# A change to a kernel

A Trainium2 kernel in raw Bass. Each change is traced through the code before it is run; then its result is given, and at the end why.

## The inputs

The reference program's inputs, by name, type and shape:

~~~text
L0_attn_x: float32 [16, 512, 128]
L0_attn_gate_w: float32 [8, 128]
L0_attn_q_w: float32 [128, 128]
L0_attn_k_w: float32 [8, 128, 128]
L0_attn_v_w: float32 [8, 128, 128]
L0_attn_fmq1_w: float32 [16, 16]
L0_attn_fmq2_w: float32 [16, 16]
L0_attn_fmk1_w: float32 [16, 16]
L0_attn_fmk2_w: float32 [16, 16]
L0_attn_norm_w: float32 [16]
L0_attn_o_w: float32 [128, 128]
L0_ffn_lin0_w: float32 [128, 128]
L0_ffn_lin0_b: float32 [128]
L0_ffn_swi1_w1: float32 [128, 128]
L0_ffn_swi1_b1: float32 [128]
L0_ffn_swi1_w2: float32 [128, 128]
L0_ffn_swi1_b2: float32 [128]
L0_ffn_gate_w: float32 [8, 128]
L0_ffn_exp_w1: float32 [8, 128, 128]
L0_ffn_exp_w3: float32 [8, 128, 128]
L0_ffn_exp_w2: float32 [8, 128, 128]
L0_ffn_sh_w1: float32 [128, 256]
L0_ffn_sh_w3: float32 [128, 256]
L0_ffn_sh_w2: float32 [256, 128]
L0_ffn_lin1_w: float32 [128, 128]
L0_ffn_lin1_b: float32 [128]
L0_ffn_swi2_w1: float32 [128, 128]
L0_ffn_swi2_b1: float32 [128]
L0_ffn_swi2_w2: float32 [128, 128]
L0_ffn_swi2_b2: float32 [128]
L0_c: float32 [16, 128]
L0_wmod: float32 [128, 768]
~~~

## The kernel

This version passes the check below. Parts that the changes do not touch are left out, as marked.

~~~python
from contextlib import ExitStack
import concourse.bass as bass
from concourse import mybir
ALU = mybir.AluOpType
ACT = mybir.ActivationFunctionType
AX = mybir.AxisListType
F32 = mybir.dt.float32
F32R = mybir.dt.float32r
BF16 = mybir.dt.bfloat16
U32 = mybir.dt.uint32
I32 = mybir.dt.int32
P = 128
D = 128
NB = 16
S = 512
NT = S // P
TILES = NB * NT
E = 8
TOPA = 2
TOPF = 4
CAP = 256
H = 8
DK = 16
ROW = 2 * D
KV = 3 * P
SUPER = (4, 4, 4, 4)
BLOCKS = tuple(-(-(NT * TOPA * n + E - 1) // 4) * 4 for n in SUPER)
NS = len(SUPER)
B0 = tuple(sum(SUPER[:s]) for s in range(NS + 1))
C0 = tuple(sum(BLOCKS[:s]) for s in range(NS + 1))
NBK = C0[NS]
# ... lines 32 to 42 left out
def adaln_block(nc, x, gate_wT, q_w, k_w, v_wT, fmT, norm_c, o_wT, lin0, lin0_b, s1w1, s1b1, s1w2, s1b2, fgateT,
                ew1, ew3, ew2, shw1, shw3, shw2, lin1, lin1_b, s2w1, s2b1, s2w2, s2b2, cT, wmod, out):
    ctx = ExitStack()
    with ctx:
        def sb(name, shape, dt=F32):
            return ctx.enter_context(nc.sbuf_tensor(name, shape, dt))
        def sem(name):
            return ctx.enter_context(nc.semaphore(name))
# ... lines 51 to 53 left out
        bank = [ctx.enter_context(nc.psum_tensor(f"bank{i}", [P, 512], F32)) for i in range(4)]
        wide = ctx.enter_context(nc.psum_tensor("wide", [P, 4, 512], F32))
# ... lines 56 to 58 left out
        hq = sb("hq", [P, TILES, ROW])
        ident = sb("ident", [P, P])
        identb = sb("identb", [P, P], BF16)
        headm = sb("headm", [P, P])
# ... lines 63 to 90 left out
        slot = ph.enter_context(nc.sbuf_tensor("slot", [P, NBK], F32))
        first = ph.enter_context(nc.sbuf_tensor("first", [P, NBK], F32))
        steps128 = ph.enter_context(nc.sbuf_tensor("steps128", [P, NT * max(SUPER)], F32))
        before = ph.enter_context(nc.sbuf_tensor("before", [P, E, E], F32))
        tri = ph.enter_context(nc.sbuf_tensor("tri", [P, P], BF16))
        ones = ph.enter_context(nc.sbuf_tensor("ones", [P, P], BF16))
# ... lines 97 to 103 left out
        q_raw = ph.enter_context(nc.sbuf_tensor("q_raw", [P, P], F32))
        fm = ph.enter_context(nc.sbuf_tensor("fm", [P, 4, P], F32))
        cT_s = ph.enter_context(nc.sbuf_tensor("cT_s", [P, NB], F32))
        wmod_s = ph.enter_context(nc.sbuf_tensor("wmod_s", [P, 6 * P], F32))
        normc = ph.enter_context(nc.sbuf_tensor("normc", [P, 1], F32))
        sgn = ph.enter_context(nc.sbuf_tensor("sgn", [P, NB], F32))
        xh = ph.enter_context(nc.sbuf_tensor("xh", [P, 2, NT, D], F32))
        hT = ph.enter_context(nc.sbuf_tensor("hT", [P, 2, S], F32))
        q1s = ph.enter_context(nc.sbuf_tensor("q1s", [P, 2, S], F32))
        qT = ph.enter_context(nc.sbuf_tensor("qT", [P, 2, S], F32))
        tw = [ph.enter_context(nc.sbuf_tensor(f"tw{i}", [P, TILES, E], F32)) for i in range(4)]
        ta = [ph.enter_context(nc.sbuf_tensor(f"ta{i}", [P, TILES], F32)) for i in range(3)]
# ... lines 116 to 169 left out
        s_scat = [sem(f"rows_scattered{s}") for s in range(NS)]
        def scatter(pool, t, k):
            s = sum(t >= NT * b for b in B0[1:])
            pool.indirect_dma_start(hs[s], bass.IndirectOffsetOnAxis(idxs[:, t, k:k + 1], 0), hq[:, t, :], None,
                                    bounds_check=BLOCKS[s] * P - 1, oob_is_err=False).then_inc(s_scat[s], 16)
# ... lines 175 to 196 left out
        with nc.Block() as block:
            @block.sync
            def _(sp):
# ... lines 200 to 208 left out
                def zero_rows(s):
                    zr = BLOCKS[s] * ROW // ZW
                    sp.dma_start(hs[s].rearrange("(p r) w -> p (r w)", p=P)
                                 .rearrange("p (r w) -> p r w", w=ZW),
                                 zero[:, :, :].to_broadcast([P, zr, ZW])).then_inc(s_z[s], 16)
# ... lines 214 to 247 left out
            def _(pool):
                made = [0]
                def link(ins):
                    made[0] += 1
                    ins.then_inc(s_mask, 1)
                    pool.wait_ge(s_mask, made[0])
# ... lines 254 to 295 left out
                pool.wait_ge(s_hqh, NB)
                pool.wait_ge(s_hqq, NB)
# ... lines 298 to 302 left out
            def _(act):
# ... lines 304 to 315 left out
                def step(i, u, at):
# ... lines 317 to 320 left out
                    if at:
                        act.wait_ge(s_hb, i)
                        act.activation(hq[:, bass.ds((i - 1) * NT, NT), 0:D],
                                       bank[6][:, :].rearrange("p (i d) -> p i d", d=D), ACT.Copy).then_inc(s_hqh, 1)
# ... lines 325 to 328 left out
                    if at:
                        act.wait_ge(s_qb, i)
                        act.activation(hq[:, bass.ds((i - 1) * NT, NT), D:ROW],
                                       bank[7][:, :].rearrange("p (i d) -> p i d", d=D), ACT.Copy).then_inc(s_hqq, 1)
# ... lines 333 to 336 left out
                steps(act, step, split_weights, lambda: act.wait_ge(s_wl, 3))
# ... lines 338 to 342 left out
            def _(pe):
                pe.wait_ge(s_w0, 16 * NW0)
                pe.wait_ge(s_silu, 1)
                for j in range(6):
                    mm = pe.matmul(bank[7][:, j * NB:(j + 1) * NB], wmod_s[:, j * P:(j + 1) * P], cT_s[:, :],
                                   start=True, stop=True)
                mm.then_inc(s_mod, 1)
                pe.wait_ge(s_bd, 1)
                mm = pe.matmul(bank[6][:, 0:2 * P], q_raw[:, :], fm[:, 0:2, :].rearrange("p f c -> p (f c)"),
                               start=True, stop=True)
                mm.then_inc(s_fold, 1)
# ... lines 354 to 361 left out
                def step(i, u, at):
                    if at < NB:
                        pe.wait_ge(s_xh, i + 1)
                        past(pe, s_hT, i)
                        for k in range(NT):
                            mm = pe.transpose(bank[0][:, k * P:(k + 1) * P], xh[:, u, k, :], ident[:, :])
                        mm.then_inc(s_xT, 1)
                    if at:
                        past(pe, s_lg, i - 1)
                        for k in range(NT):
                            mm = pe.matmul(bank[1][:, k * E:(k + 1) * E], hT[:, 1 - u, k * P:(k + 1) * P], gA[:, :],
                                           start=True, stop=True)
                        mm.then_inc(s_lgp, 1)
                        past(pe, s_hqh, i - 1)
                        for k in range(NT):
                            mm = pe.transpose(bank[6][:, k * P:(k + 1) * P], hT[:, 1 - u, k * P:(k + 1) * P],
                                              ident[:, :])
                        mm.then_inc(s_hb, 1)
# ... lines 380 to 385 left out
                    if at:
                        pe.wait_ge(s_qf, i)
                        past(pe, s_hqq, i - 1)
                        for k in range(NT):
                            mm = pe.transpose(bank[7][:, k * P:(k + 1) * P], qT[:, 1 - u, k * P:(k + 1) * P],
                                              ident[:, :])
                        mm.then_inc(s_qb, 1)
                steps(pe, step)
                pe.wait_ge(s_hT, NB)
                for n, (s0, s1) in enumerate(PARTS):
                    pe.wait_ge(s_selb, n + 1)
                    for s in range(s0, s1):
# ... lines 398 to 402 left out
                        for d in range(nt):
                            mm = pe.matmul(bank[1][:, lo + d * E:hi], ones[:, :], flat[:, 0:(nt - d) * E],
                                           start=(d == 0), stop=(d == nt - 1), skip_group_check=True)
                    mm.then_inc(s_cnt, 1)
# ... lines 407 to 410 left out
            def _(dve):
                count = [0]
                def link(ins):
                    count[0] += 1
                    ins.then_inc(s_ch, 1)
                    dve.wait_ge(s_ch, count[0])
# ... lines 417 to 455 left out
                def step(i, u, at):
# ... lines 457 to 462 left out
                    if at < NB:
                        dve.wait_ge(s_q1, i + 1)
                        past(dve, s_qb, i - 1)
                        dve.scalar_tensor_tensor(out=qT[:, u, :], in0=bank[3 + 2 * u][:, :], scalar=DK ** -0.5,
                                                 in1=q1s[:, u, :], op0=ALU.mult, op1=ALU.mult).then_inc(s_qf, 1)
                normalise(0, 0)
                steps(dve, step)
                for par in range(2):
                    link(dve.tensor_reduce(parity[:, par:par + 1],
                                           headm[:, :].rearrange("p (h r) -> p h r", r=2 * DK)[:, :, par * DK],
                                           AX.X, ALU.add))
                dve.wait_ge(s_w1, 16 * NW1)
                link(dve.tensor_scalar(oT[:, :], oT[:, :], normc[:, 0:1], None, ALU.mult))
                dve.wait_ge(s_lg, NB)
                def route(n, s0, s1):
                    lo, hi = NT * B0[s0], NT * B0[s1]
                    tiles, size = slice(lo, hi), hi - lo
                    one, two, left, t, prod, pos = (v[:, tiles, :] for v in (tw[0], tw[1], tw[3], tw[2], selp, lg))
                    m, kept, row = (v[:, tiles] for v in ta)
                    pick(dve, link, pos, one, t, m)
                    link(dve.scalar_tensor_tensor(out=left, in0=one, scalar=LOW, in1=pos, op0=ALU.mult, op1=ALU.add))
                    pick(dve, link, left, two, t, m)
                    link(dve.tensor_reduce(m, pos, AX.X, ALU.max))
                    link(dve.tensor_tensor(t, pos, m.unsqueeze(2).to_broadcast([P, size, E]), ALU.subtract))
                    dve.sem_inc(s_e0, 1)
                    link(dve.tensor_tensor(left, one, two, ALU.add))
# ... lines 489 to 492 left out
                    link(dve.tensor_reduce(m, t, AX.X, ALU.add))
                    link(dve.reciprocal(kept, m))
                    link(dve.tensor_tensor(t, t, kept.unsqueeze(2).to_broadcast([P, size, E]), ALU.mult))
                    dve.wait_ge(s_cnt, n + 1)
                    columns = slice(lo * E, hi * E)
# ... lines 498 to 500 left out
                    for s in range(s0, s1):
                        nb, nk = SUPER[s], BLOCKS[s]
                        own = slice(NT * (B0[s] - B0[s0]), NT * (B0[s + 1] - B0[s0]))
                        cs = slice(C0[s], C0[s + 1])
# ... lines 505 to 508 left out
                        number = us[:, NT * nb - 1, :].unsqueeze(2).to_broadcast([P, E, NT * nb])
                        link(dve.tensor_tensor(counts[:, :, 0:NT * nb], number,
                                               steps128[:, 0:NT * nb].unsqueeze(1).to_broadcast([P, E, NT * nb]),
                                               ALU.is_gt))
                        link(dve.tensor_reduce(nblk[:, :], counts[:, :, 0:NT * nb], AX.X, ALU.add))
                        link(dve.tensor_tensor(shift[:, :, :], before[:, :, :],
                                               nblk[:, :].unsqueeze(1).to_broadcast([P, E, E]), ALU.mult))
                        link(dve.tensor_reduce(base[:, :], shift[:, :, :], AX.X, ALU.add))
                        link(dve.tensor_scalar(base[:, :], base[:, :], float(P), None, ALU.mult))
                        link(dve.tensor_tensor(ps, ps, base[:, :].unsqueeze(1).to_broadcast([P, NT * nb, E]), ALU.add))
                        se, sg, lm = segend[:, 0:nb, :], segbeg[:, 0:nb, :], limit[:, 0:nb, :]
                        link(dve.tensor_tensor(se, ub4[:, :, NT - 1, :],
                                               base[:, :].unsqueeze(1).to_broadcast([P, nb, E]), ALU.add))
                        link(dve.tensor_scalar(lm, se, -float(CAP), None, ALU.add))
                        link(dve.tensor_tensor(kb4, pb4, lm.unsqueeze(2).to_broadcast([P, nb, NT, E]), ALU.is_ge))
# ... lines 524 to 527 left out
                        sl = slot[:, cs].unsqueeze(2).to_broadcast([P, nk, nb * E])
                        wi = within[:, 0:nk, 0:nb * E]
                        link(dve.tensor_tensor(wi, sl, sg.rearrange("p b e -> p (b e)").unsqueeze(1)
                                               .to_broadcast([P, nk, nb * E]), ALU.is_ge))
                        link(dve.tensor_tensor(wi, wi, se.rearrange("p b e -> p (b e)").unsqueeze(1)
                                               .to_broadcast([P, nk, nb * E]), ALU.mult))
                        link(dve.tensor_reduce(ends[:, cs], wi, AX.X, ALU.max))
                        wx = within[:, 0:nk, 0:E - 1]
                        link(dve.tensor_tensor(wx, first[:, cs].unsqueeze(2).to_broadcast([P, nk, E - 1]),
                                               base[:, 1:E].unsqueeze(1).to_broadcast([P, nk, E - 1]), ALU.is_ge))
                        link(dve.tensor_reduce(which[:, cs], wx, AX.X, ALU.add))
                    dve.sem_inc(s_seg, 1)
                    for s, oh in enumerate((one, two)):
                        link(dve.tensor_tensor(prod, oh, pos, ALU.mult))
                        link(dve.tensor_reduce(row, prod, AX.X, ALU.add))
                        link(dve.tensor_copy(idxs[:, tiles, s], row))
                    dve.sem_inc(s_routed, 1)
                    for s, oh in enumerate((one, two)):
                        link(dve.tensor_tensor(prod, oh, t, ALU.mult))
                        link(dve.tensor_reduce(wslot[:, tiles, s], prod, AX.X, ALU.add))
                    cs = slice(C0[s0], C0[s1])
                    link(dve.tensor_scalar(which[:, cs], which[:, cs], float(KV), None, ALU.mult))
# ... lines 550 to 552 left out
                    link(dve.scalar_tensor_tensor(out=endrel[:, cs], in0=gap[:, cs], scalar=float(CAP),
                                                  in1=endrel[:, cs], op0=ALU.is_le, op1=ALU.mult))
                    link(dve.tensor_scalar(kmask[:, cs], endrel[:, cs], float(P), None, ALU.is_gt))
# ... lines 556 to 560 left out
                    link(dve.tensor_scalar(carry[:, cs], erel[:, cs], float(P), None, ALU.is_gt))
# ... lines 562 to 565 left out
        def kept(name, shape, dt=F32):
            return pp.enter_context(nc.sbuf_tensor(name, shape, dt))
        gst = kept("gst", [P, 2, NT * TOPA, D])
        NV = NT * H + NT
        var = kept("var", [P, NV])
        inv = kept("inv", [P, NV])
        tmp = kept("tmp", [P, NV])
        offset = kept("offset", [P, NT])
        jt = kept("jt", [P, S])
        jh = kept("jh", [P, S])
        jm = kept("jm", [P, S])
        js = kept("js", [P, S])
        bst = kept("bst", [P, NT, 6])
        mv = kept("mv", [P, NT, 2])
        RT = 4 * NT
        left, one, equal, picked, ex = (kept(f"choice{i}", [P, RT, E]) for i in range(5))
        top = kept("top", [P, RT])
        logit = kept("logit", [P, RT, E])
        wq = kept("wq", [P, 4, E, NT])
        wrow = kept("wrow", [E * NT, 4, P])
        h_all = hq[:, :, D:ROW]
# ... lines 587 to 591 left out
        s_cc = sem("combine_chain")
        s_on = sem("heads_normalised")
        s_onT = sem("heads_turned")
        s_onc = sem("heads_copied")
        s_y = sem("projected")
        s_yc = sem("gated")
        s_yT = sem("gated_turned")
# ... lines 599 to 604 stand in the diff
        s_fT = sem("ff_turned")
        s_fh = sem("ff_modulated")
        s_l0 = sem("ff_linear")
        s_l0c = sem("ff_linear_copied")
# ... lines 609 to 612 left out
        s_rl = sem("router_products")
        s_rlc = sem("router_copied")
        s_rk = sem("router_chain")
        s_x1 = sem("router_exponent")
# ... lines 617 to 623 stand in the diff
            b, rest = divmod(slot - step - J1[0], PERIOD)
            return b if rest == 0 and 0 <= b < batches else None
        def group(step, slot):
            b = at(step + 16, slot)
            return b // 4 if b is not None and b % 4 == 3 else None
        def halves_of(b):
            return gst[:, b % 2, :, :].rearrange("p (i s) d -> p i s d", s=TOPA)
        def post_pool(pool, slot):
            for k in range(NT * TOPA):
                b = at(k - GATHER, slot)
                if b is not None:
                    u, s = b % 2, sum(b >= x for x in B0[1:])
                    if k == 0:
                        for i in range(2):
                            pool.wait_ge(s_os[i], 16 * ((C0[s + 1] // 2 + 1 - i) // 2))
                        if b >= 2:
                            pool.wait_ge(s_onT, b - 1)
                    t = b * NT + k // TOPA
# ... lines 642 to 647 stand in the diff
                if b is not None:
                    act.wait_ge(s_g[b % 2], 16 * NT * TOPA * (b // 2 + 1))
                    for k in range(4 * half, 4 * half + 4):
                        ins = act.activation(gst[:, b % 2, k, :], gst[:, b % 2, k, :], ACT.Copy,
                                             scale=wslot[:, b * NT + k // TOPA, k % TOPA:k % TOPA + 1])
                    ins.then_inc(s_gw, 1)
            b = at(-8, slot)
            if b is not None:
# ... lines 656 to 658 left out
            if b is not None:
# ... lines 660 to 662 left out
            if b is not None:
# ... lines 664 to 666 left out
            if b is not None:
# ... lines 668 to 670 left out
                for i in range(NT):
                    ins = act.activation(js[:, i * D:(i + 1) * D], x_all[:, b * NT + i, :], ACT.Identity,
                                         bias=offset[:, i:i + 1], scale=inv[:, NT * H + i:NT * H + i + 1])
                ins.then_inc(s_fx, 1)
            b = at(9, slot)
            if b is not None:
# ... lines 677 to 680 left out
            if b is not None:
# ... lines 682 to 684 left out
            if b is not None:
# ... lines 686 to 688 left out
            if r is not None:
                act.wait_ge(s_rk, ROUTE * r + 2)
                act.activation(ex[:, :, :], ex[:, :, :], ACT.Exp).then_inc(s_x1, 1)
            r = group(12, slot)
            if r is not None:
# ... lines 694 to 698 left out
        def post_pe(pe, slot):
            def turn_job(src):
                for i in range(NT):
                    mm = pe.transpose(bank[3][:, i * P:(i + 1) * P], src[:, i, :], ident[:, :])
                return mm
            def by_tile(src):
                return src[:, :].rearrange("p (i d) -> p i d", d=D)
# ... lines 706 to 708 left out
            if b is not None:
                pe.wait_ge(s_on, b + 1)
# ... lines 711 to 714 left out
            if b is not None:
# ... lines 716 to 718 left out
            if b is not None:
# ... lines 720 to 722 left out
            if b is not None:
                pe.wait_ge(s_fx, b + 1)
# ... lines 725 to 731 left out
            if b is not None:
                pe.wait_ge(s_fh, b + 1)
                if b + 1 < NB:
# ... lines 735 to 737 left out
            if b is not None:
# ... lines 739 to 741 left out
            if b is not None:
# ... lines 743 to 745 left out
            if b is not None:
                pe.wait_ge(s_h2, b + 1)
                for i in range(NT):
                    mm = pe.matmul(bank[3][:, i * E:(i + 1) * E], h_all[:, b * NT + i, :], gF[:, :],
                                   start=True, stop=True)
                mm.then_inc(s_rl, 1)
            r = group(12, slot)
            if r is not None:
                pe.wait_ge(s_rk, ROUTE * (r + 1))
                pe.wait_ge(s_rlc, min(4 * r + 5, NB))
                for i in range(4):
                    mm = pe.transpose(bank[3][0:E * NT, i * P:(i + 1) * P],
                                      wq[:, i, :, :].rearrange("p e i -> p (e i)"), ident[:, :])
                mm.then_inc(s_wt, 1)
        def post_freed(dve, slot):
            b = at(2, slot)
            if b is not None:
                dve.wait_ge(s_yT, b + 1)
                xb = x_all[:, b * NT:(b + 1) * NT, :]
                dve.tensor_tensor(xb, bank[3][:, :].rearrange("p (i d) -> p i d", d=D), xb, ALU.add).then_inc(s_x2, 1)
            b = at(15, slot)
            if b is not None:
                dve.wait_ge(s_w2, b + 1)
                dve.scalar_tensor_tensor(out=h_all[:, b * NT:(b + 1) * NT, :],
                                         in0=bank[3][:, :].rearrange("p (i d) -> p i d", d=D),
                                         scalar=bias[:, 2:3], in1=js[:, :].rearrange("p (i d) -> p i d", d=D),
                                         op0=ALU.add, op1=ALU.mult).then_inc(s_h2, 1)
            b = at(16, slot)
            if b is not None:
                dve.wait_ge(s_rl, b + 1)
                dve.tensor_copy(logit[:, b % 4 * NT:(b % 4 + 1) * NT, :],
                                bank[3][:, 0:NT * E].rearrange("p (i e) -> p i e", e=E)).then_inc(s_rlc, 1)
# ... lines 778 to 795 stand in the diff
                        link(n, dve.scalar_tensor_tensor(out=y, in0=t, scalar=1.5, in1=y, op0=ALU.add,
                                                         op1=ALU.mult))
            def route(r, part):
                logits = logit[:, :, :]
                m = top[:, :]
                mb = m.unsqueeze(2).to_broadcast([P, RT, E])
                def link(n, ins):
                    ins.then_inc(s_rk, 1)
                    dve.wait_ge(s_rk, ROUTE * r + n)
                if part == 1:
                    link(1, dve.tensor_reduce(m, logits, AX.X, ALU.max))
                    link(2, dve.tensor_tensor(ex[:, :, :], logits, mb, ALU.subtract))
                elif part < 10:
# ... lines 809 to 811 left out
                    if not later:
                        link(n + 1, dve.tensor_reduce(m, src, AX.X, ALU.max))
                        link(n + 2, dve.tensor_tensor(equal[:, :, :], src, mb, ALU.is_equal))
                        link(n + 3, dve.tensor_tensor(equal[:, :, :], equal[:, :, :],
                                                      eslot[:, :].unsqueeze(1).to_broadcast([P, RT, E]), ALU.mult))
                        link(n + 4, dve.tensor_reduce(m, equal[:, :, :], AX.X, ALU.max))
                    else:
# ... lines 819 to 821 left out
                        else:
                            link(n + 6, dve.tensor_tensor(picked[:, :, :], picked[:, :, :], one[:, :, :], ALU.add))
                        if k < TOPF - 1:
                            link(n + 7, dve.scalar_tensor_tensor(out=left[:, :, :], in0=one[:, :, :], scalar=LOW,
                                                                 in1=src, op0=ALU.mult, op1=ALU.add))
                elif part == 10:
                    dve.wait_ge(s_x1, r + 1)
                    link(30, dve.tensor_tensor(ex[:, :, :], ex[:, :, :], picked[:, :, :], ALU.mult))
                    link(31, dve.tensor_reduce(m, ex[:, :, :], AX.X, ALU.add))
                else:
# ... lines 832 to 834 left out
                    link(33, dve.tensor_tensor(wq[:, :, :, :].rearrange("p b e i -> p b i e"),
                                               ex[:, :, :].rearrange("p (b i) e -> p b i e", i=NT),
                                               m.rearrange("p (b i) -> p b i", i=NT).unsqueeze(3)
                                               .to_broadcast([P, 4, NT, E]), ALU.mult))
            b = at(-9, slot)
            if b is not None:
                dve.wait_ge(s_gw, 2 * b + 2)
                gv = halves_of(b)
                dve.tensor_tensor(gv[:, :, 0, :], gv[:, :, 0, :], gv[:, :, 1, :], ALU.add).then_inc(s_gs, 1)
            b = at(-7, slot)
            if b is not None:
                v = var[:, 0:NT * H]
                dve.wait_ge(s_gq, b + 1)
                dve.tensor_reduce(v.rearrange("p (i h) -> p i h", h=H),
                                  halves_of(b)[:, :, 1, :].rearrange("p i (h d) -> p i h d", d=DK), AX.X,
                                  ALU.add).then_inc(s_cc, 1)
                dve.wait_ge(s_cc, 2 * b + 1)
                dve.tensor_scalar(v, v, 1.0 / DK, EPS, ALU.mult, ALU.add).then_inc(s_cc, 1)
                dve.wait_ge(s_cc, 2 * b + 2)
            b = at(3, slot)
            if b is not None:
# ... lines 856 to 860 left out
            if b is not None:
                dve.wait_ge(s_ne, 2 * b + 1)
                for i in range(NT):
                    ins = dve.bn_aggr(mv[:, i, :], bst[:, i, :])
                ins.then_inc(s_ne, 1)
# ... lines 866 to 872 stand in the diff
                    if step == -3 and b:
                        dve.scalar_tensor_tensor(out=offset[:, :], in0=mv[:, :, 0], scalar=-1.0,
                                                 in1=inv[:, NT * H:NV], op0=ALU.mult,
                                                 op1=ALU.mult).then_inc(s_no, 1)
            b = at(-2, slot)
            if b is not None:
                gv = halves_of(b)
                r = inv[:, 0:NT * H].rearrange("p (i h) -> p i h", h=H)
                dve.tensor_tensor(gv[:, :, 1, :].rearrange("p i (h d) -> p i h d", d=DK),
                                  gv[:, :, 0, :].rearrange("p i (h d) -> p i h d", d=DK),
                                  r.unsqueeze(3).to_broadcast([P, NT, H, DK]), ALU.mult).then_inc(s_on, 1)
            for part in range(1, 12):
                r = group(part, slot)
                if r is not None:
# ... lines 887 to 891 left out
        def rows_of(u, lo, hi):
            return hq[:, (u * E + lo) * NT:(u * E + hi) * NT, 0:D]
        def load_weights(sp, b):
            if b % 4 == 0:
                sp.wait_ge(s_cw, 16 * (b // 4 + 1))
            sp.dma_start(rows_of(b % 2, 0, E),
                         cw[b].unsqueeze(0).to_broadcast([P, E * NT, P])).then_inc(s_cb[b % 2], 16)
        ph = ExitStack()
        def tb(name, shape, dt=F32):
            return ph.enter_context(nc.sbuf_tensor(name, shape, dt))
        rows = tb("rows", [P, 3, 2, ROW])
        turned = tb("turned", [P, 3, 2, 2, P])
        k1s = tb("k1s", [P, 2, P])
# ... lines 905 to 913 stand in the diff
        s_t = sem("rows_turned")
        s_te = sem("turned_copied")
        s_kv = sem("k_v_products")
        s_ve = sem("k1_v_copied")
# ... lines 918 to 926 left out
        s_sh = sem("states_masked")
# ... lines 928 to 934 left out
        def is_block(n):
            return 0 <= n < NBK
        ITERATIONS = range(-6, NBK)
        with nc.Block() as block:
            @block.gpsimd
            def _(pool):
                sent = [NT * TOPA * B0[1]]
                def scatters(n):
                    for s in range(1, NS):
                        lo, hi = NT * TOPA * B0[s], NT * TOPA * B0[s + 1]
                        begin, end = C0[s - 1] - 6, C0[s] - 14
                        while lo <= sent[0] < hi and (sent[0] - lo) * (end - begin) <= (n - begin) * (hi - lo):
                            if sent[0] == lo:
                                pool.wait_ge(s_z[s], 16)
                            scatter(pool, sent[0] // TOPA, sent[0] % TOPA)
                            sent[0] += 1
                for n in ITERATIONS:
# ... lines 952 to 957 stand in the diff
            def _(sp):
                hv = [t.rearrange("(g a p) w -> g p a w", a=2, p=P) for t in hs]
                ov = [t.rearrange("(g a p) d -> g p a d", a=2, p=P) for t in orow]
                def part(g):
                    s = sum(2 * g >= c for c in C0[1:])
                    return s, g - C0[s] // 2
                def load(g):
                    s, i = part(g)
                    if i == 0:
                        sp.wait_ge(s_scat[s], 16 * NT * TOPA * SUPER[s])
# ... lines 968 to 984 left out
            def _(act):
# ... lines 986 to 992 left out
                def keep_products(n):
# ... lines 994 to 999 left out
                    act.activation(vx[:, n % 6, :, 0:DK], bank[1][:, P:2 * P].rearrange("q (h d) -> q h d", d=DK),
# ... lines 1001 to 1009 left out
                def mask_k(n):
# ... lines 1011 to 1013 left out
                    act.activation(km[:, n % 4, :], kf[:, n % 4, :], ACT.Copy,
# ... lines 1015 to 1045 left out
            def _(pe):
                place = [pe.alloc_register(f"expert{i}") for i in range(4)]
                def turn(g):
# ... lines 1049 to 1055 left out
                    for part in range(2):
                        for a in range(2):
                            mm = pe.transpose(bank[0][:, (2 * part + a) * P:(2 * part + a + 1) * P],
                                              rows[:, g % 3, a, part * D:(part + 1) * D], ident[:, :])
                    mm.then_inc(s_t, 1)
# ... lines 1061 to 1069 left out
                def turn_k(g):
                    pe.wait_ge(s_te, min(g + 2, PAIRS))
                    for n in (2 * g, 2 * g + 1):
                        pe.wait_ge(s_kf, n + 1)
                        mm = pe.transpose(bank[0][:, n % 2 * P:(n % 2 + 1) * P], kf[:, n % 4, :], ident[:, :])
                    mm.then_inc(s_kt, 1)
                def turn_outputs(g):
                    pe.wait_ge(s_oc, g + 1)
                    pe.wait_ge(s_te, min(g + 4, PAIRS))
                    for a in range(2):
                        mm = pe.transpose(bank[0][:, (2 + a) * P:(3 + a) * P], oTs[:, a * P:(a + 1) * P], ident[:, :])
                    mm.then_inc(s_ot, 1)
                def scores(n):
# ... lines 1083 to 1086 left out
                    for par in range(2):
                        for p in range(4):
                            r = slice(32 * p, 32 * p + 32)
                            mm = pe.matmul(wide[:, p, par * P:(par + 1) * P], kx[r, n // 2 % 2, par, a * P:(a + 1) * P],
                                           turned[r, n // 2 % 3, 1, a, :], start=True, stop=True)
                    mm.then_inc(s_s, 1)
                def states(g, n):
                    for step, semaphore in ((0, s_onc), (1, s_yc), (2, s_x2), (9, s_fh), (13, s_l0c), (14, s_sg),
                                            (15, s_h2), (16, s_rlc)):
                        for slot in (n - 2, n - 1):
                            b = at(step, slot)
                            if b is not None:
                                pe.wait_ge(semaphore, b + 1)
                    for slot in (n - 2, n - 1):
                        if group(12, slot) is not None:
                            pe.wait_ge(s_wc, group(12, slot) + 1)
# ... lines 1103 to 1118 stand in the diff
                    for par in range(2):
                        for p in range(4):
                            mm = pe.matmul(bank[2][32 * p:32 * p + 32, n % 2 * P:(n % 2 + 1) * P],
                                           v[:, (4 * p + par) * DK:(4 * p + par + 2) * DK],
                                           att[:, n % 2, p, par * P:(par + 1) * P], start=False, stop=True,
                                           skip_group_check=True)
                    mm.then_inc(s_o, 1)
                for n in ITERATIONS:
# ... lines 1127 to 1141 left out
                    if not odd and here(h + 1):
                        pe.wait_ge(s_sh, h + 2)
# ... lines 1144 to 1147 left out
            def _(dve):
                def k_features(n):
# ... lines 1150 to 1153 left out
                    dve.tensor_tensor(kf[:, n % 4, :], bank[1][:, 2 * P:3 * P], k1s[:, n % 2, :],
                                      ALU.mult).then_inc(s_kf, 1)
                def mask_scores(n):
# ... lines 1157 to 1159 left out
                    dve.scalar_tensor_tensor(out=att[:, n % 2, :, :],
                                             in0=reach[:, :, :].rearrange("p a c -> p (a c)").unsqueeze(1)
                                             .to_broadcast([P, 4, 2 * P]),
                                             scalar=endrel[:, n:n + 1], in1=wide[:, :, 0:2 * P],
                                             op0=ALU.is_lt, op1=ALU.mult).then_inc(s_a, 1)
                def mask_states(g):
# ... lines 1166 to 1173 stand in the diff
                    if n >= 4:
                        dve.wait_ge(s_o, n - 3)
                    dve.scalar_tensor_tensor(out=sm[:, n % 4, :], in0=sm[:, (n + 3) % 4, :], scalar=carry[:, n:n + 1],
                                             in1=sh[:, n % 2, :], op0=ALU.mult, op1=ALU.add).then_inc(s_sm, 1)
                def mask_q(n):
                    dve.wait_ge(s_te, n // 2 + 1)
                    if n >= 4:
                        dve.wait_ge(s_o, n - 3)
# ... lines 1182 to 1188 stand in the diff
                for n in ITERATIONS:
                    h, odd = divmod(n, 2)
                    if is_block(n + 1):
                        mask_scores(n + 1)
# ... lines 1193 to 1204 left out
        hp = tb("hp", [P, 2, 2, S], F32R)
        s_hl = sem("hidden_parts")
        def hidden_parts(pool, b, u):
            pool.wait_ge(s_h2, b + 1)
            h = h_all[:, b * NT:(b + 1) * NT, :]
            high, low = (hp[:, u, k, :].rearrange("p (i d) -> p i d", d=D) for k in range(2))
# ... lines 1211 to 1213 left out
        RING = 3
        eg, ep = (kvw[:, i * RING * S:(i + 1) * RING * S].rearrange("p (r t) -> p r t", t=S) for i in range(2))
        epp = tb("epp", [P, RING, 2, S], F32R)
        ys = tb("ys", [P, S])
        l1 = tb("l1", [P, S])
        tg = tb("tg", [P, S])
        t2 = tb("t2", [P, S])
        t3 = tb("t3", [P, S])
        fin = tb("fin", [P, 2, NT, D])
        NU = E + SH
        UNITS = NB * NU
# ... lines 1225 to 1246 left out
        with nc.Block() as block:
            @block.gpsimd
            def _(pool):
                for b in range(2):
                    hidden_parts(pool, b, b)
                for k in range(UNITS):
                    b, n = divmod(k, NU)
                    if n < E:
                        if n == 0:
                            pool.wait_ge(s_cb[b % 2], 16 * (b // 2 + 1))
                        pool.wait_ge(s_es, k + 1)
# ... lines 1258 to 1263 stand in the diff
            @block.sync
            def _(sp):
                ov = out.rearrange("b (i p) d -> b p i d", p=P)
                load_weights(sp, 0)
                load_weights(sp, 1)
                for b in range(NB):
                    if b + 2 < NB:
# ... lines 1271 to 1276 left out
                for u in range(2):
                    sp.wait_ge(s_out[u], 16 * (NB // 2))
            @block.tensor
            def _(pe):
                def up(k):
# ... lines 1282 to 1288 left out
                    for ps, w in ((gate_bank[k % 2], w1p), (up_bank[k % RING], w3p)):
                        for wk, hk in PASSES:
                            mm = pe.matmul(ps[:, :], w[:, wk, n, :], hp[:, b % 2, hk, :], start=(wk + hk == 0),
                                           stop=(hk == 1))
                    mm.then_inc(s_eg, 1)
                def down(k):
# ... lines 1295 to 1298 left out
                    for wk, hk in PASSES:
                        mm = pe.matmul(bank[0][:, :], w2p[:, wk, n, :], epp[:, k % RING, hk, :],
                                       start=(n + wk + hk == 0), stop=(n == NU - 1 and hk == 1))
                    mm.then_inc(s_ey, 1)
                def tail(b, n):
# ... lines 1304 to 1306 left out
                    elif n == T2:
                        pe.wait_ge(s_t1c, b + 1)
                        pe.matmul(bank[7][:, :], mat[:, 4, :], l1[:, :], start=True, stop=True).then_inc(s_t2, 1)
                    elif n == T3:
                        pe.wait_ge(s_t2c, b + 1)
                        pe.matmul(bank[7][:, :], mat[:, 5, :], l1[:, :], start=True, stop=True).then_inc(s_t3, 1)
                    elif n == T4:
                        pe.wait_ge(s_t4, b + 1)
                        for i in range(NT):
                            mm = pe.transpose(bank[7][:, i * P:(i + 1) * P], t3[:, i * P:(i + 1) * P], ident[:, :])
                        mm.then_inc(s_t5, 1)
                for k in range(UNITS + NU):
                    b, n = divmod(k, NU)
                    if b < NB:
                        up(k)
                    post_pe(pe, NBK + k)
# ... lines 1323 to 1327 left out
            def _(act):
                def tail(b, n):
# ... lines 1330 to 1335 left out
                    elif n == T2 + 1:
                        act.wait_ge(s_t2, b + 1)
                        act.activation(tg[:, :], bank[7][:, :], ACT.Silu, bias=bias[:, 4:5]).then_inc(s_t2c, 1)
                    elif n == T3 + 1:
                        act.wait_ge(s_t3c, b + 1)
                        act.activation(t3[:, :], t2[:, :], ACT.Copy, scale=mods[:, 5, b:b + 1]).then_inc(s_t4, 1)
                for k in range(UNITS + NU):
# ... lines 1343 to 1345 left out
                    if b < NB:
# ... lines 1347 to 1354 left out
                    post_act(act, NBK + k)
            @block.vector
            def _(dve):
                def tail(b, n):
                    if n == T3 + 1:
                        dve.wait_ge(s_t3, b + 1)
                        dve.wait_ge(s_t2c, b + 1)
                        dve.scalar_tensor_tensor(out=t2[:, :], in0=bank[7][:, :], scalar=bias[:, 5:6], in1=tg[:, :],
                                                 op0=ALU.add, op1=ALU.mult).then_inc(s_t3c, 1)
                    elif n == T4 + 1:
# ... lines 1365 to 1367 left out
                        dve.tensor_tensor(fin[:, b % 2, :, :], bank[7][:, :].rearrange("p (i d) -> p i d", d=D),
                                          x_all[:, b * NT:(b + 1) * NT, :], ALU.add).then_inc(s_fin, 1)
# ... lines 1370 to 1417 left out
~~~

## The check

Each version is built for the chip and then run in the instruction-level simulator with its race detector on. The run must end, and the outputs must be finite and agree with the reference within bounds. A version can fail by a data race, a semaphore race, a deadlock, NaN or inf, wrong values, a read of memory that it has not written, or a refusal by the build. The simulator fills memory that was never written with NaN and refuses most reads of bytes that still belong to an earlier tile.

## Change 1, to the kernel above

~~~diff
--- before.py
+++ after.py
@@ -599,6 +599,7 @@
         s_x2 = sem("residual_added")
         s_ne = sem("norm_statistics")
         s_nv = sem("norm_variance")
+        s_np = sem("root_inverted")
         s_nc = sem("deviation_chain")
         s_no = sem("norm_offset")
         s_fx = sem("ff_normalised")
@@ -617,7 +618,7 @@
         s_wt = sem("weights_turned")
         s_wc = sem("weights_copied")
         s_cw = sem("weights_spread")
-        PERIOD, GATHER, CHAIN, ROUTE = 10, 19, 10, 33
+        PERIOD, GATHER, CHAIN, ROUTE = 10, 19, 3, 33
         J1 = [C0[1] + 46 + PERIOD * b for b in range(NB)]
         assert all(J1[B0[s]] - GATHER >= C0[s + 1] + 3 for s in range(NS))
         def at(step, slot, batches=NB):
@@ -642,6 +643,17 @@
                     pool.indirect_dma_start(gst[:, u, k, :], None, orow[s],
                                             bass.IndirectOffsetOnAxis(idxs[:, t, k % TOPA:k % TOPA + 1], 0),
                                             bounds_check=BLOCKS[s] * P - 1, oob_is_err=False).then_inc(s_g[u], 16)
+        def roots_of(b):
+            return slice(0 if b < NB else NT * H, NV if b else NT * H)
+        def post_roots(pool, slot):
+            b = at(-5, slot, NB + 1)
+            if b is not None:
+                pool.wait_ge(s_cc, 2 * min(b + 1, NB))
+                pool.wait_ge(s_nv, b)
+                if b:
+                    pool.wait_ge(s_on, b)
+                    pool.wait_ge(s_fx, b - 1)
+                pool.tensor_tensor(inv[:, roots_of(b)], var[:, roots_of(b)], tmp[:, roots_of(b)], ALU.pow).then_inc(s_np, 1)
         def post_act(act, slot):
             for half in range(2):
                 b = at(half - 11, slot)
@@ -778,18 +790,15 @@
                 dve.wait_ge(s_rlc, b + 1)
         def post_dve(dve, slot):
             def invert(b, lo, hi):
-                r = slice(0 if b < NB else NT * H, NV if b else NT * H)
-                y, v, t = inv[:, r], var[:, r], tmp[:, r]
+                y, v, t = (w[:, roots_of(b)] for w in (inv, var, tmp))
                 def link(n, ins):
                     ins.then_inc(s_nc, 1)
                     dve.wait_ge(s_nc, CHAIN * b + n)
                 for n in range(lo, hi):
                     if n == 1:
-                        link(n, dve.tensor_scalar(y.bitcast(I32), v.bitcast(I32), -0.5, float(0x5f3759df), ALU.mult,
-                                                  ALU.add))
-                    elif n % 3 == 2:
+                        dve.wait_ge(s_np, b + 1)
                         link(n, dve.tensor_tensor(t, y, y, ALU.mult))
-                    elif n % 3 == 0:
+                    elif n == 2:
                         link(n, dve.scalar_tensor_tensor(out=t, in0=t, scalar=-0.5, in1=v, op0=ALU.mult,
                                                          op1=ALU.mult))
                     else:
@@ -866,7 +875,7 @@
                 dve.wait_ge(s_ne, 2 * b + 2)
                 dve.tensor_scalar(var[:, NT * H:NV], mv[:, :, 1], EPS, None, ALU.add).then_inc(s_nv, 1)
                 dve.wait_ge(s_nv, b + 1)
-            for step, ops in ((-5, (1, 4)), (-4, (4, 8)), (-3, (8, CHAIN + 1))):
+            for step, ops in ((-3, (1, CHAIN + 1)),):
                 b = at(step, slot, NB + 1)
                 if b is not None:
                     invert(b, *ops)
@@ -905,9 +914,11 @@
         kx = tb("kx", [P, 2, 2, 2 * P])
         vx = tb("vx", [P, 6, H, 2 * DK])
         att = tb("att", [P, 2, 4, 2 * P])
-        sh = tb("sh", [P, 2, P])
-        kf, km, qm, sm = (hq[:, 4 * i:4 * i + 4, 0:D] for i in range(4))
-        assert NT * B0[1] >= 16
+        sh = tb("sh", [P, 2, 2 * DK])
+        sm = tb("sm", [P, 4, 2 * DK])
+        pairm = tb("pairm", [P, 2 * DK])
+        kf, km, qm = (hq[:, 4 * i:4 * i + 4, 0:D] for i in range(3))
+        assert NT * B0[1] >= 12
         oTs = tb("oTs", [P, 2 * P])
         ob = tb("ob", [P, 2, 2, D])
         s_ld = [sem(f"rows_loaded{i}") for i in range(3)]
@@ -952,6 +963,7 @@
                     if n > 0:
                         pool.wait_ge(s_a, n)
                     post_pool(pool, n)
+                    post_roots(pool, n)
                     scatters(n)
                 assert sent[0] == NT * TOPA * NB
             @block.sync
@@ -1103,16 +1115,20 @@
                     for m in (2 * g, 2 * g + 1):
                         pe.wait_ge(s_km, m + 1)
                         pe.wait_ge(s_ve, m + 1)
-                        mm = pe.matmul(bank[3][:, m % 2 * P:(m % 2 + 1) * P], km[:, m % 4, :], vx[:, m % 6, :, 0:DK],
-                                       start=True, stop=True)
+                        for p in range(4):
+                            r = slice(32 * p, 32 * p + 32)
+                            mm = pe.matmul(bank[3][r, m % 2 * 2 * DK:(m % 2 + 1) * 2 * DK], km[:, m % 4, r],
+                                           vx[:, m % 6, 2 * p:2 * p + 2, 0:DK], start=True, stop=True)
                     mm.then_inc(s_st, 1)
                 def carried(n):
                     if n >= 2:
                         pe.wait_ge(s_oc, n // 2)
                     pe.wait_ge(s_sm, n)
                     pe.wait_ge(s_qm, n + 1)
-                    pe.matmul(bank[2][:, n % 2 * P:(n % 2 + 1) * P], sm[:, (n + 3) % 4, :], qm[:, n % 4, :],
-                              start=(n % 2 == 0), stop=True, skip_group_check=True)
+                    for p in range(4):
+                        r = slice(32 * p, 32 * p + 32)
+                        pe.matmul(bank[2][r, n % 2 * P:(n % 2 + 1) * P], sm[r, (n + 3) % 4, :], qm[r, n % 4, :],
+                                  start=(n % 2 == 0), stop=True, skip_group_check=True)
                 def attend(n):
                     pe.wait_ge(s_a, n + 1)
                     v = vx[:, n % 6, :, :].rearrange("q h c -> q (h c)")
@@ -1166,8 +1182,9 @@
                     dve.wait_ge(s_st, g + 1)
                     if g:
                         dve.wait_ge(s_sm, 2 * g)
-                    dve.tensor_tensor(sh[:, :, :], bank[3][:, 0:2 * P].rearrange("p (a c) -> p a c", c=P),
-                                      headm[:, :].unsqueeze(1).to_broadcast([P, 2, P]), ALU.mult).then_inc(s_sh, 1)
+                    dve.tensor_tensor(sh[:, :, :], bank[3][:, 0:4 * DK].rearrange("p (a c) -> p a c", c=2 * DK),
+                                      pairm[:, :].unsqueeze(1).to_broadcast([P, 2, 2 * DK]),
+                                      ALU.mult).then_inc(s_sh, 1)
                 def sum_state(n):
                     dve.wait_ge(s_sh, n // 2 + 1)
                     dve.wait_ge(s_sm, n)
@@ -1182,7 +1199,7 @@
                     dve.scalar_tensor_tensor(out=qm[:, n % 4, :], in0=column[:, :], scalar=erel[:, n:n + 1],
                                              in1=turned[:, n // 2 % 3, 1, n % 2, :], op0=ALU.is_lt,
                                              op1=ALU.mult).then_inc(s_qm, 1)
-                dve.wait_ge(s_scat[0], 16 * NT * TOPA * SUPER[0])
+                dve.tensor_reduce(pairm[:, :], headm[:, :].rearrange("p (g c) -> p c g", c=2 * DK), AX.X, ALU.max)
                 dve.memset(sm[:, 3, :], 0.0)
                 dve.memset(vx[:, :, :, :], 0.0).then_inc(s_vz, 1)
                 dve.wait_ge(s_vz, 1)
@@ -1258,6 +1275,7 @@
                         g = eg[:, k % RING, :].rearrange("p (i t) -> p i t", t=P)
                         pool.tensor_tensor(g, g, rows_of(b % 2, n, n + 1), ALU.mult).then_inc(s_eu, 1)
                     post_pool(pool, NBK + k)
+                    post_roots(pool, NBK + k)
                     if n == 3 and 0 < b < NB - 1:
                         pool.wait_ge(s_eg, NU * b)
                         hidden_parts(pool, b + 1, (b + 1) % 2)
~~~

### Trace

1. The diff in order.
   - New semaphore `s_np`; `CHAIN` goes from 10 to 3.
   - New `roots_of` and `post_roots`: Pool writes `inv` from `var` and `tmp` with `ALU.pow`.
   - `invert`: the integer seed is gone, link 1 waits on `s_np`, and links 1 to 3 make one Newton step at step -3.
   - `sh` shrinks to [P,2,32], `sm` becomes its own [P,4,32], `pairm` [P,32] is new; `kf, km, qm` stay in `hq` tiles 0 to 11.
   - `post_roots` is called in both Pool loops.
   - `states` makes four M=32 matmuls into `bank[3]`; `carried` makes four K=32, M=32 matmuls into `bank[2]`.
   - `mask_states` uses `pairm`.
   - The DVE wait on `s_scat[0]` is removed and a reduce into `pairm` added.

2. Semaphore counts of `invert`. Each b from 0 to 16 gives links 1, 2, 3, with targets 3b+1, 3b+2, 3b+3. The increments meet them. `s_np` is incremented once per b, and DVE waits for b+1. At b=16, `at(-5, slot, NB + 1)` gives 17 increments and DVE's last target is 17. The counts agree.

3. Can Pool and DVE wait on each other? For b=0, Pool at step -5 needs `s_cc >= 2` (DVE step -7) and `s_nv >= 0`. For b=5 it needs `s_cc >= 12`, `s_nv >= 5`, `s_on >= 5`, `s_fx >= 4`. With PERIOD 10, batch 4's step -2 is 7 slots before batch 5's step -5, and its variance at steps 3 and up to -5+10=5 comes on DVE with printed wait `s_nv, b + 1`. DVE needs `s_np` only at step -3, two slots later. For b=16 it needs `s_cc >= 32`, `s_nv >= 16`, `s_on >= 16`, `s_fx >= 15`. The exact step of the variance is in a part left out, but it precedes `invert` on DVE as it did in the old order at step -5. No cycle appears.

4. Is the write of `inv` ordered against its readers? The head part is read by DVE at step -2, which increments `s_on`, and Pool waits `s_on >= b`. The norm part `inv[:, 32:36]` is read by DVE for `offset` at step -3, earlier in the same in-order queue than that `s_on`. ACT reads it as `scale` and increments `s_fx`; roots b overwrite the values of batch b-2, and `pool.wait_ge(s_fx, b - 1)` covers that. DVE's Newton writes and reads of `tmp` for b-1 also precede `s_on = b`.

5. Operand of the new instruction: `inv`, `var`, `tmp` are all F32 in SBUF, on Pool, so the rule that GPSIMD cannot touch PSUM is not in play. The Trainium skill does not say whether Pool has `pow`; nothing printed refuses it.

6. What is in `tmp` when Pool reads it? The instruction is `pool.tensor_tensor(inv[:, roots_of(b)], var[:, roots_of(b)], tmp[:, roots_of(b)], ALU.pow)`, so the third operand is the exponent and has to be -0.5. The writers printed are link 1 (`t = y * y`) and link 2 (`t = t * -0.5 * v`), both after `dve.wait_ge(s_np, b + 1)`. For b=0 the range is 0:32. DVE's first write of `tmp[:, 0:32]` waits for `s_np >= 1`, which only the Pool instruction that reads `tmp` gives. So the first write comes strictly after the first read. No memset of `tmp` is in the diff, and in the old code `tmp` was pure scratch that link 2 wrote first. Parts of the old code are left out, but no added line fills it with an exponent.

7. Trip b=1: range 0:36. Columns 0:32 hold link 2's result of b=0, columns 32:36 were touched by nobody, since `roots_of(0)` stops at `NT * H` = 32. That is a second first-read of unwritten bytes. At b=16 the range is 32:36, written by b=15.

8. Would a correct start even be enough? After one good step link 2 leaves -0.5·v·y², close to -0.5. If the exponent is -0.5(1+e), then y carries the factor v^(-e/2), and the next `tmp` is about -0.5(1 - e·ln v). For |ln v| above 1 the exponent's error grows per batch, so the reuse as exponent is fragile too. This ranks below step 6.

9. Removed `dve.wait_ge(s_scat[0], 512)`: do `kf`, `km`, `qm` now overwrite `hq` tiles 0 to 11 while the scatters of batches 0 to 3 still read them? `load(0)` has `sp.wait_ge(s_scat[s], 16 * NT * TOPA * SUPER[s])` with s=0, i=0, that is 512. `qm` waits on `s_te`, which follows the transposes of `rows`; `kf` is the product of `bank[1]` values made from those, and `km` follows `kf`. The ordering runs through that load. `sm[:, 3, :]`, memset early, no longer lies in `hq`.

10. `pairm[p, c]` is the max over g of `headm[p, 32g + c]`: for head parity of p it is 1 on the matching 16 columns. It is written by DVE before `memset(vx)`, whose completion raises `s_vz`; DVE waits for that, so `mask_states` reads settled data.

11. `states`: outputs `bank[3][r, 0:32]` and `[r, 32:64]`, lhsT `km[:, m % 4, r]` is 128×32, rhs is 128×(2·16). Each is a single start/stop group, and `mask_states` reads 64 columns, `4 * DK`. The shapes agree.

12. `carried`: K = rows 32p, output quadrant p of `bank[2]`. Four row tiles write one bank, in four different quadrants. The measured collision in the Trainium skill's PSUM page is per bank × quadrant, though its vendor quotation bars different row tiles from one bank at the same time; a residual hardware doubt. The flags: for even n, start clears each quadrant, `attend(n)` adds; for odd n the bits of columns 128:256 are clear, so it overwrites and then adds. This holds.

13. Space: `sh` loses 768 bytes per partition, `sm` adds 512 and `pairm` 128. The total falls.

14. Weighing. The fault of step 6 is met on every schedule, at the first `post_roots`, in the main phase before any `inv` is used. `tmp` is never written beforehand, so the read finds either NaN fill or bytes left by earlier tensors. If only the fill were seen, NaN would pass through `pow` into `inv` and the output, which makes E the neighbour; as the first event it is the read itself. The collision doubt of step 12 and the drift of step 8 rank lower. The forecast is a failure by reading unwritten memory.

Verdict before the run: it reads memory that it has not written, or goes out of bounds (chance of passing: 6 in 100).

### Result

The version read memory that it had not written, or went out of bounds.

~~~text
RuntimeError: Attempt to read data for sbuf tensor tmp (id: 80) accessed memory that's potentially conflicting with
  - lg (line 97, 
~~~

## Trying a fix

Step 6 found this fault: `tmp`, named in the message, is the exponent of `post_roots`, but only `invert` writes it, after `s_np`. The cut message shows its bytes conflicting with `lg` (line 97). Steps 7 and 8 need the same cure: a separate exponent of -0.5.

~~~diff
--- before.py
+++ after.py
@@ -571,4 +571,5 @@
         inv = kept("inv", [P, NV])
         tmp = kept("tmp", [P, NV])
+        rootexp = kept("rootexp", [P, 1])
         offset = kept("offset", [P, NT])
         jt = kept("jt", [P, S])
@@ -654,5 +655,7 @@
                     pool.wait_ge(s_on, b)
                     pool.wait_ge(s_fx, b - 1)
-                pool.tensor_tensor(inv[:, roots_of(b)], var[:, roots_of(b)], tmp[:, roots_of(b)], ALU.pow).then_inc(s_np, 1)
+                r = roots_of(b)
+                pool.tensor_tensor(inv[:, r], var[:, r], rootexp[:, 0:1].to_broadcast([P, r.stop - r.start]),
+                                   ALU.pow).then_inc(s_np, 1)
         def post_act(act, slot):
             for half in range(2):
@@ -797,5 +800,5 @@
                 for n in range(lo, hi):
                     if n == 1:
-                        dve.wait_ge(s_np, b + 1)
+                        dve.wait_ge(s_np, b + 2)
                         link(n, dve.tensor_tensor(t, y, y, ALU.mult))
                     elif n == 2:
@@ -951,4 +954,6 @@
             def _(pool):
                 sent = [NT * TOPA * B0[1]]
+                pool.memset(rootexp[:, :], -0.5).then_inc(s_np, 1)
+                pool.wait_ge(s_np, 1)
                 def scatters(n):
                     for s in range(1, NS):
~~~

`rootexp` is filled and waited for on Pool before the first root, and nothing rewrites it. The memset is the first increment of `s_np`, so root b brings it to b + 2, the new DVE target; the last is 18, from 1 + 17. The tile adds four bytes per partition before padding. The remaining risks are the broadcast operand in `pow`, space in left-out parts, and a fault elsewhere in change 1 that the first read hid. Chance of passing: 80 in 100.

The patched version passed the check.

The run confirms that with a set exponent Pool's `pow` and the broadcast operand pass the build and simulator; the patched version was not run on a chip. The patch cures the fault and keeps every part of the change. It gives up only the plain meaning of `s_np`, whose first count is now the memset; a semaphore of its own would have left the target `b + 1` alone. No run tested the shifted count apart.

## Why change 1 failed

The rule of the case, that an operand needs a writer before its first read, comes from the message and the check. A chip would be harmed too: by the code, leftover bytes would serve as the exponent (not run).

In the kernel before the change `tmp` was scratch: the `n % 3 == 2` link wrote it before the next link read it.

The trace in hindsight. Step 6 decided it, and steps 6 and 7 both hold. The message settles step 14's alternative: the bytes were flagged as possibly `lg`'s, not seen as NaN. The patched version settles step 5's doubt as far as build and simulator go: `ALU.pow` on Pool is accepted. It also lacks the faults of steps 7 and 8, since every column reads the one constant in `rootexp`. It keeps the row tiles of step 12 and the removed wait of step 9; the simulator passed both, which does not settle the chip doubt in step 12. Steps 3 and 9 lean partly on left-out lines, for the slot of the variance and for the chain from load to `kf`.

To carry over. When a scratch buffer becomes an input of a new instruction, on the same engine or another, list its writers and check that, for every byte read, one of them puts the needed value there before the first read. That writer must not itself wait for that read; a later one that overwrites the value has to be ordered after every read that needs it.
